# A change to a kernel

A Trainium2 kernel in raw Bass. Each change is traced through the code before it is run; then its result is given, and at the end why.

## The inputs

From the reference program:

~~~python
kernel_name = 'mk_gnn_resnorm_d2_gnn_r32_673f43'
_drawn_inputs = setup_inputs
def setup_inputs(seed: int=0):
    np.random.seed(seed)
    _w = jnp.asarray
    def _rec_inputs():
        import jax
        import jax.numpy as jnp
        _gk = jax.random.key(seed)
        x = 0.5001 + 0.2887 * jax.random.normal(jax.random.fold_in(_gk, 1), (3125, 128), jnp.float32)
        _s = jax.random.randint(jax.random.fold_in(_gk, 2), (50000,), 0, 3125, jnp.int32)
        _d = jax.random.randint(jax.random.fold_in(_gk, 3), (50000,), 0, 3125, jnp.int32)
        _loop = jnp.arange(3125, dtype=jnp.int32)
        src = jnp.concatenate([_s, _d, _loop])
        dst = jnp.concatenate([_d, _s, _loop])
        _o = jnp.argsort(dst, stable=True)
        src = src[_o]
        dst = dst[_o]
        edge_type_9 = jax.random.randint(jax.random.fold_in(_gk, 12), (103125,), 0, 9, jnp.int32)
        return (x, src, dst, edge_type_9)
    x, src, dst, edge_type_9 = _rec_inputs()
    def _L0_gnn_setup():
        import jax, jax.numpy as jnp
        import numpy as np
        N_NODES = 50000
        HIDDEN = 128
        N_REL = 9
        N_LAYERS = 3
        N_EDGES = 18750
        key = jax.random.key(seed)
        k1, k2, k3, k4, k5 = jax.random.split(key, 5)
        edge_index = jax.random.randint(k1, (2, N_EDGES), 0, N_NODES, dtype=jnp.int64 if jax.config.jax_enable_x64 else jnp.int32)
        edge_type = jax.random.randint(k2, (N_EDGES,), 0, N_REL, dtype=edge_index.dtype)
        embeddings = jax.random.uniform(k3, (N_NODES, HIDDEN), dtype=jnp.float32)
        weights = jax.random.uniform(k4, (N_LAYERS, N_REL, HIDDEN, HIDDEN), dtype=jnp.float32)
        biases = jax.random.uniform(k5, (N_LAYERS, N_REL, HIDDEN), dtype=jnp.float32)
        return {'edge_index': edge_index, 'edge_type': edge_type, 'embeddings': embeddings, 'weights': weights, 'biases': biases}
    _L0_gnn_all = _L0_gnn_setup()
    _L0_gnn_in = {k: v for k, v in _L0_gnn_all.items() if k in ('weights', 'biases')}
    del _L0_gnn_all
    def _L1_gnn_setup():
        import jax, jax.numpy as jnp
        import numpy as np
        N_NODES = 1250
        N_EDGES = 20000
        D_FEAT = 128
        key = jax.random.key(seed)
        k1, k2, k3, k4 = jax.random.split(key, 4)
        x = jax.random.normal(k1, (N_NODES, D_FEAT), dtype=jnp.float32)
        beta = jax.random.uniform(k2, (1,), dtype=jnp.float32)
        row = jax.random.randint(k3, (N_EDGES,), 0, N_NODES)
        col = (row + 1 + jax.random.randint(k4, (N_EDGES,), 0, N_NODES - 1)) % N_NODES
        edge_index = jnp.stack([row, col]).astype(jnp.int64)
        return {'x': x, 'beta': beta, 'edge_index': edge_index}
    _L1_gnn_all = _L1_gnn_setup()
    _L1_gnn_in = {k: v for k, v in _L1_gnn_all.items() if k in ('beta',)}
    del _L1_gnn_all
    return {'x': x, 'src': src, 'dst': dst, 'edge_type_9': edge_type_9, 'L0_gnn_weights': _L0_gnn_in['weights'], 'L0_gnn_biases': _L0_gnn_in['biases'], 'L1_gnn_beta': _L1_gnn_in['beta']}
def setup_inputs(seed=0):
    import zlib
    import numpy as np
    out = dict(_drawn_inputs(seed))
    spreads = {}
    factors = {}
    for name, (base, spread) in spreads.items():
        noise = np.random.default_rng([zlib.crc32(name.encode()), seed]).standard_normal(out[name].shape)
        drawn = base * np.exp(spread * noise) if base else spread * noise
        out[name] = jnp.asarray(drawn.astype(out[name].dtype))
    for name, factor in factors.items():
        out[name] = (out[name] * factor).astype(out[name].dtype)
    return out
~~~

## The kernel

This version passes the check below. Parts that the changes do not touch are left out, as marked.

~~~python
from contextlib import ExitStack
import concourse.bass as bass
from concourse import mybir
F32 = mybir.dt.float32
BF16 = mybir.dt.bfloat16
F16 = mybir.dt.float16
I32 = mybir.dt.int32
I16 = mybir.dt.int16
ALU = mybir.AluOpType
ACT = mybir.ActivationFunctionType
AX = mybir.AxisListType
P = 128
U = 8
HALF = 4
G = 2
# ... lines 16 to 22 stand in the diff
def gnn_program(nc, x, src, dst, edge_type, weights, biases, beta, out):
    N, D = x.shape
    E = src.shape[0]
    L, R = weights.shape[0], weights.shape[1]
    NB = -(-N // P)
    NP = NB * P
    LAST = N - (NB - 1) * P
    RF = R * D
    ET = -(-E // (P * U)) * U
    FULL = E // ET
    REST = E - FULL * ET
    assert D == P and FULL == P - 1 and G == 2
    NK = NB + 1
    PAD_ROW = NB * P
    NT = -(-(E + NB * (P - 1)) // (P * U)) * U
    GP = G * P
    NA = -(-(E + NB * (GP - 1)) // GP * G // U) * U
    NG = NA // G
    TW = NA + RING
    assert (E + NB * (P - 1)) // P <= NT and (E + NB * (GP - 1)) // GP * G <= NA and NT % (2 * U) == 0
    INVALID = 64
    assert NB < INVALID
    SG = HALF // G
    SR = RING // HALF
    NS = NA // HALF
# ... lines 48 to 54 stand in the diff
    BLOCK_MUL = -(-(1 << BLOCK_SHIFT) // NB)
    assert CP <= REST and EP % U == 0 and U == 2 * KR and HW <= 512 and NT <= 1 << DIGIT
    assert R * NP < 1 << ROW_BIT and ROW_BIT + 7 <= 2 * DIGIT
    assert all(b * BLOCK_MUL >> BLOCK_SHIFT == b // NB for b in range(R * NB))
    HL = 2 * D + 4
    G3 = 3 * D
    XC = RF // G3
    XB = 5
    XBANKS = [7, 0, 1, 2, 3]
    XU = 5
    assert NB % XU == 0 and RF % G3 == 0
    XN = NB // XU
    HC = -(-NG // P)
    BANKS = -(-NP // 512)
    PIECES = [[(c, max(512 * c, i * XU * P), min(512 * (c + 1), (i + 1) * XU * P)) for c in range(BANKS)
               if max(512 * c, i * XU * P) < min(512 * (c + 1), (i + 1) * XU * P)] for i in range(XN)]
    FREE = [-(-min(512 * (c + 1), NP) // (XU * P)) for c in range(BANKS)]
    assert BANKS == 7 and HC * P <= 512
    table = nc.dram_tensor("scattered_edges", (P * NT, 1), I32, kind="Internal").ap()
    xt = nc.dram_tensor("x_of_type", (R * NP, D), F32, kind="Internal").ap()
    yt = nc.dram_tensor("attended_rows", (NP, HL), F32, kind="Internal").ap()
    with ExitStack() as ctx:
        def sb(name, shape, dt=F32):
            return ctx.enter_context(nc.sbuf_tensor(name, shape, dt))
        def sem(name):
            return ctx.enter_context(nc.semaphore(name))
        nodes = sb("nodes", [P, NB, D])
        wsb = sb("wsb", [P, L * R, D])
        bias = sb("bias", [P, L * RF])
        hT = sb("hT", [P, NP])
        ident = sb("ident", [P, P])
        maskb = sb("maskb", [P, P], BF16)
# ... lines 87 to 92 stand in the diff
        blk = sb("blk", [P, TW])
        iota_g = sb("iota_g", [P, NG])
        iota_h = sb("iota_h", [P, HC])
        endcol = sb("endcol", [P, 4])
        lastg = sb("lastg", [P, HC, NB])
        nogrp = sb("nogrp", [P, NB])
        fresh = sb("fresh", [P, NG])
        hist = sb("hist", [P, NG + 1])
        blkc = sb("blkc", [P, NG], I32)
        blka = sb("blka", [P, NG], I32)
        betab = sb("betab", [P, 1])
        idx = sb("idx", [P, RING], I32)
        oh = sb("oh", [P, U, P])
        sm = sb("sm", [P, 12, NK])
        smi = sb("smi", [P, 2, NK], I32)
        wide = sb("wide", [P, TW])
        blkt = sb("blkt", [P, NT], I32)
        words = sb("words", [P, NB + NA])
        shift = sb("shift", [P, NG, G])
        REGION = 25 * 1024
        region = sb("region", [P, REGION])
        used = [0]
        def part(words, dt=F32):
            a = region[:, used[0]:used[0] + words]
            used[0] += words
            assert used[0] <= REGION, used[0]
            return a if dt == F32 else a.bitcast(dt)
# ... lines 120 to 126 stand in the diff
        word = part(ET, I32)
        iota_s = part(NT // 2, F16)
        used[0] = NK * ET // 2
        cols = part((EP + KR) * 4)
        few = part(2 * KR * 4).rearrange("p (h w) -> p h w", h=2)
        oh_q = part(KR * P, F16).rearrange("p (u d q) -> p u d q", u=KR, d=2)
# ... lines 133 to 141 stand in the diff
        xst = part(XU * RF).rearrange("p (u w) -> p u w", u=XU)
        used[0] = 0
        gat = part(RING * HL).rearrange("p (u w) -> p u w", u=RING)
        rows = part(NB * HL).rearrange("p (b w) -> p b w", b=NB)
        acc = part(NB * (D + 1)).rearrange("p (b w) -> p b w", b=NB)
        gt = part(2 * GP2).rearrange("p (s w) -> p s w", s=2)
        yb = part(2 * SG * P).rearrange("p (s w) -> p s w", s=2)
        neg = part(GP2, BF16).rearrange("p (s w) -> p s w", s=2)
        pr = part(2 * GP2).rearrange("p (s w) -> p s w", s=2)
        pt = part(2 * GP2).rearrange("p (s w) -> p s w", s=2)
        ntm = part(2 * SG).rearrange("p (s w) -> p s w", s=2)
        old = part(2 * SG).rearrange("p (s w) -> p s w", s=2)
        dif = part(2 * SG).rearrange("p (s w) -> p s w", s=2)
# ... lines 155 to 160 stand in the diff
        lastm = sb("lastm", [P, NB])
        fold = sb("fold", [P, 4, NB])
        ps = ctx.enter_context(nc.psum_tensor("ps", [P, 8, 512], F32))
        agg = ps[:, 0:7, :].rearrange("p k n -> p (k n)")
        s_edges = sem("s_edges")
        s_const = sem("s_const")
        s_pool = sem("s_pool")
        s_d = sem("s_d")
# ... lines 169 to 176 stand in the diff
        s_srt = sem("s_srt")
        s_feat = sem("s_feat")
        s_hb = sem("s_hb")
        s_mv = sem("s_mv")
        s_xm = sem("s_xm")
        s_xe = sem("s_xe")
        s_xd = [sem(f"s_xd{u}") for u in range(XU)]
# ... lines 184 to 208 left out
        marks = {}
        block = ctx.enter_context(nc.Block())
        def block_of(eng, offsets, k, most, n=SG):
            return nc.values_load_multi_w_load_instructions(
                offsets[0:1, bass.ds(k * n, n)], engines=[eng.engine], min_val=0, max_val=most)[1]
        def reg_wait(eng, s, value):
            eng.wait_ge(s, value)
            eng.nop(nofuse=True)
        def store_x(eng, i, u):
            xv = xt.rearrange("(r n) d -> n r d", r=R)
            eng.dma_start(xv[bass.ds(i * (XU * P) + u * P, P), :, :],
                          xst[:, u, :].rearrange("p (r d) -> p r d", r=R)).then_inc(s_xd[u], 16)
        @block.vector
        def _(dve):
            steps = [0]
            def step(ins, mark=None):
                steps[0] += 1
                ins.then_inc(s_d, 1)
                dve.wait_ge(s_d, steps[0])
                if mark:
                    marks[mark] = steps[0]
            dve.sem_inc(s_used, U)
            dve.sem_inc(s_put, KR)
            dve.sem_inc(s_pv, SR)
# ... lines 233 to 249 stand in the diff
            step(nc_.tensor_tensor(posi, srci, posi, ALU.add))
            step(nc_.scalar_tensor_tensor(out=word, in0=typei, scalar=float(NP), in1=dsti,
                                          op0=ALU.mult, op1=ALU.add))
# ... lines 253 to 258 stand in the diff
            eqf = eq.rearrange("p b t -> p (b t)")
            step(nc_.tensor_tensor_scan(cum.rearrange("p b t -> p (b t)"), eqf, eqf, 0.0,
                                        ALU.add, ALU.bypass))
            ends, cnt, prev, pre, tot, til, te, ts, off = (sm[:, i, :] for i in range(9))
            step(nc_.tensor_copy(ends, cum[:, :, ET - 1]))
            step(nc_.memset(prev[:, 0:1], 0.0))
            step(nc_.tensor_copy(prev[:, 1:NK], ends[:, 0:NK - 1]))
            step(nc_.tensor_tensor(cnt, ends, prev, ALU.subtract), "counts")
            dve.wait_ge(s_t, 2)
            step(nc_.tensor_copy(pre, ps[:, 0, 0:NK]))
            step(nc_.tensor_copy(tot, ps[:, 1, 0:NK]), "totals")
# ... lines 270 to 280 left out
            def place(lo, n):
                def term(b):
                    nc_.scalar_tensor_tensor(out=tmps[b % 3][:, 0:n], in0=cum[:, b, lo:lo + n],
                                             scalar=off[:, b:b + 1], in1=eq[:, b, lo:lo + n],
                                             op0=ALU.add, op1=ALU.mult).then_inc(s_d, 1)
                    steps[0] += 1
                term(0)
                for b in range(NK):
# ... lines 289 to 291 left out
                    dve.wait_ge(s_d, before)
                    nc_.tensor_tensor(pos[:, lo:lo + n], pos[:, lo:lo + n], tmps[b % 3][:, 0:n],
                                      ALU.add).then_inc(s_d, 1)
                    steps[0] += 1
                dve.wait_ge(s_d, steps[0])
# ... lines 297 to 311 left out
            for n, a in enumerate((tg, te, odd)):
                step(nc_.tensor_tensor_reduce(out=sm[:, 11, :], in0=ident[:, 0:NK], in1=a, scale=1.0, scalar=0.0,
# ... lines 314 to 316 left out
            past_g, move, past_t = rowf[:, 0:NG], blk[:, 0:NG], gix[:, 0:NT].bitcast(F32)
# ... lines 318 to 322 left out
            dve.wait_ge(s_t, 3)
            bg = hist[:, 1:NG + 1]
            step(nc_.tensor_copy(bg, ps[:, 7, 0:NG]))
            nc_.tensor_scalar(blkc[:, :], bg, float(P), None, ALU.mult)
            nc_.tensor_scalar(blka[:, :], bg, float(D + 1), None, ALU.mult)
            for n in range(2):
                nc_.tensor_scalar(blkt[:, n * HW:(n + 1) * HW], ps[:, 5 + n, 0:HW], float(P), None, ALU.mult)
            nc_.memset(hist[:, 0:1], BIG)
# ... lines 331 to 336 stand in the diff
            nc_.tensor_scalar(parts[2], word[:, CP:ET], DIGIT, None, ALU.arith_shift_right)
            step(nc_.tensor_scalar(parts[3], word[:, CP:ET], (1 << DIGIT) - 1, None, ALU.bitwise_and))
# ... lines 339 to 345 stand in the diff
            with dve.Fori(0, EP // U) as i:
                for u in range(U):
                    h, k = u // KR, u % KR
                    if k == 0:
                        dve.wait_ge(s_few, i * 2 + (h + 1))
# ... lines 351 to 356 left out
                    if k == 1:
                        reg_wait(dve, s_cell, i * U + u)
                        take_few(1 - h, i * U + (h + 1) * KR)
            dve.wait_ge(s_put, KR + EP)
            for n in range(2):
                nc_.tensor_copy(wide[:, n * HW:(n + 1) * HW], ps[:, n, 0:HW]).then_inc(s_d, 1)
            steps[0] += 2
            dve.wait_ge(s_d, steps[0])
            for n in range(2):
                ins = nc_.scalar_tensor_tensor(out=wide[:, n * HW:(n + 1) * HW], in0=wide[:, n * HW:(n + 1) * HW],
# ... lines 367 to 378 left out
            def move_tiles(i):
                reg_wait(dve, s_mv, i * 2 + 1)
# ... lines 381 to 383 left out
                reg_wait(dve, s_mv, i * 2 + 2)
                nc_.tensor_tensor(wide[:, 0:NA], wide[:, 0:NA], blk[:, 0:NA], ALU.add).then_inc(s_mv, 1)
            def find_nodes():
                g, v, w = blk[:, 0:NA].bitcast(I32), tab[:, :], nix[:, 0:NA]
                dve.wait_ge(s_mv, 2 * (NB + 1) + 1)
                step(nc_.tensor_scalar(g, wide[:, 0:NA], -1.0, None, ALU.add))
                step(nc_.tensor_scalar(v, g, ROW_BIT, None, ALU.arith_shift_right))
                nc_.tensor_copy(wide[:, 0:NA], v)
                step(nc_.tensor_scalar(g, g, (1 << ROW_BIT) - 1, None, ALU.bitwise_and))
                step(nc_.tensor_scalar(g, g, float(R * NP - 1), None, ALU.min))
# ... lines 394 to 397 left out
                                              op0=ALU.mult, op1=ALU.add))
            def put_idx(source, lo, h):
                nc_.tensor_copy(idx[:, h * HALF:(h + 1) * HALF],
                                source[:, bass.ds(lo, HALF)]).then_inc(s_idx, 1)
# ... lines 402 to 432 stand in the diff
                    step(nc_.tensor_tensor(fresh[:, 1:NG], bg[:, 1:NG], bg[:, 0:NG - 1], ALU.not_equal))
                    nc_.memset(fresh[:, 0:1], BIG)
                    step(nc_.tensor_scalar(fresh[:, 1:NG], fresh[:, 1:NG], 2 * BIG, -BIG, ALU.mult, ALU.add))
                    read_table()
                put_idx(gix, 0, 0)
                put_idx(gix, HALF, 1)
                if l == 0:
                    nc_.memset(wide[:, 0:NA], 0.0).then_inc(s_mv, 1)
                if l == 1:
                    find_nodes()
                def match(i, moving):
                    for u in range(U):
                        dve.wait_ge(s_used, i * U + (NT * l + u + 1))
                        nc_.tensor_scalar(oh[:, u, :], iota_r[:, :], rowf[:, bass.ds(i * U + u, 1)], None,
                                          ALU.is_equal).then_inc(s_oh, 1)
                        if u % HALF == HALF - 1:
                            reg_wait(dve, s_used, i * U + (U + NT * l + u + 1))
# ... lines 450 to 453 left out
                if moves:
                    with dve.Fori(0, moves) as i:
                        match(i, True)
                with dve.Fori(moves, NT // U) as i:
                    match(i, False)
            dve.wait_ge(s_used, U + NT * L)
            for i in range(XN):
                for c, lo, hi in PIECES[i]:
                    ins = nc_.tensor_copy(hT[:, lo:hi], agg[:, lo:hi])
                ins.then_inc(s_feat, 1)
            def moments(z, b):
                return nc_.bn_stats(stats[:, b, :], z[:, b, :])
            def gather_moments():
# ... lines 467 to 473 stand in the diff
                dve.wait_ge(s_t, T0 + b // 4 + 1)
                ins = nc_.tensor_tensor(nodes[:, b:b + n, :].rearrange("p b d -> p (b d)"),
                                        nodes[:, b:b + n, :].rearrange("p b d -> p (b d)"),
                                        ps[:, b // 4, 0:n * P], ALU.add)
            step(ins, "added")
            for b in range(NB):
                ins = moments(nodes, b)
            step(ins)
            gather_moments()
            dev, rt = sm[:, 9, 0:NB], sm[:, 10, 0:NB]
            nc_.tensor_scalar(rt, mv[:, :, 1], float(D), None, ALU.mult)
# ... lines 485 to 489 left out
            for b in range(NB):
                ins = nc_.tensor_scalar(rows[:, b, D:2 * D], nodes[:, b, :], mv[:, b, 0:1], mv[:, b, 1:2],
                                        ALU.subtract, ALU.mult)
                if b % XU == XU - 1:
                    ins.then_inc(s_pl, 1)
# ... lines 495 to 511 left out
            for b in range(0, NB, 4):
                n = min(4, NB - b)
                dve.wait_ge(s_t, T0 + 7 + b // 4 + 1)
                ins = nc_.tensor_scalar(hT[:, b * P:(b + n) * P], ps[:, b // 4, 0:n * P], betab[:, 0:1],
# ... lines 516 to 524 left out
            def attend_step(k, j, on):
# ... lines 526 to 537 left out
                if 4 in on:
# ... lines 539 to 542 left out
                    reg_wait(dve, s_pv, v + (SR + 1))
# ... lines 544 to 548 left out
                if 4 in on:
                    reg_wait(dve, s_ac, v * SG + 1)
                    fold(1)
                if 0 in on:
                    reg_wait(dve, s_mx, k + 1)
# ... lines 554 to 557 left out
                    if later or j >= 2:
                        reg_wait(dve, s_tr, k - 1)
                    put_idx(nix, k * HALF + 4 * HALF, (j + 4) % SR)
                    reg_wait(dve, s_nm, k + 1)
                    nc_.tensor_tensor(old[:, s, :], hist[:, bass.ds(k * SG, SG)],
                                      fresh[:, bass.ds(k * SG, SG)], ALU.max).then_inc(s_od, 1)
                    if later or j >= 2:
                        dve.wait_ge(s_sl, k - 1)
                    reg_wait(dve, s_od, k + 1)
# ... lines 567 to 574 left out
            dve.wait_ge(s_t, T0 + 7 + 7 + 2)
# ... lines 576 to 588 left out
            for i in range(XN + 1):
                if i < XN:
                    dve.wait_ge(s_se, i + 1)
                    for b in range(i * XU, (i + 1) * XU):
                        ins = nc_.scalar_tensor_tensor(out=fin[:, b, :], in0=acc[:, b, 0:D],
                                                       scalar=w_acc[:, b:b + 1], in1=fin[:, b, :],
                                                       op0=ALU.mult, op1=ALU.add)
                    ins.then_inc(s_d, 1)
                    steps[0] += 1
                if i:
                    dve.wait_ge(s_d, steps[0] - (i < XN))
                    for b in range((i - 1) * XU, i * XU):
                        ins = moments(fin, b)
            step(ins)
# ... lines 603 to 606 left out
            for b in range(NB):
                ins = nc_.tensor_scalar(fin[:, b, :], fin[:, b, :], mv[:, b, 0:1], mv[:, b, 1:2],
                                        ALU.subtract, ALU.mult)
                if b % XU == XU - 1:
                    ins.then_inc(s_res, 1)
        @block.sync
# ... lines 613 to 619 stand in the diff
            sp.dma_start(nodes[0:LAST, NB - 1, :], x[(NB - 1) * P:N, :]).then_inc(s_const, 16)
            sp.dma_start(nodes[LAST:P, NB - 1, :], x[0:P - LAST, :]).then_inc(s_const, 16)
            sp.dma_start(wsb[:, :, :], weights.rearrange("l r e f -> e (l r) f")).then_inc(s_const, 16)
            sp.dma_start(bias[:, :], biases.rearrange("l r f -> (l r f)").partition_broadcast(P)).then_inc(s_const, 16)
            sp.dma_start(betab[:, :], beta.partition_broadcast(P)).then_inc(s_const, 16)
# ... lines 625 to 648 stand in the diff
                sp.wait_ge(s_un, i + 1)
                sp.dma_start(yv[:, i * XU:(i + 1) * XU, :], rows[:, i * XU:(i + 1) * XU, :]).then_inc(s_yt, 16)
            for i in range(XN):
                sp.wait_ge(s_res, i + 1)
                lo, hi = i * XU, min((i + 1) * XU, NB - 1)
                sp.dma_start(out[lo * P:hi * P, :].rearrange("(b p) d -> p b d", p=P),
                             fin[:, lo:hi, :]).then_inc(s_out, 16)
            sp.dma_start(out[(NB - 1) * P:N, :], fin[0:LAST, NB - 1, :]).then_inc(s_out, 16)
            sp.wait_ge(s_out, 16 * (XN + 1))
        @block.gpsimd
        def _(pool):
            nc_ = pool
            nc_.memset(ident[:, :], 0.0).then_inc(s_pool, 1)
            nc_.memset(ltri, 1.0).then_inc(s_pool, 1)
            nc_.memset(ones, 1.0).then_inc(s_pool, 1)
# ... lines 664 to 669 left out
            nc_.iota(iota_s, pattern=[[1, NT]], base=0, channel_multiplier=0,
                     allow_small_or_imprecise_dtypes=True).then_inc(s_pool, 1)
            pool.wait_ge(s_pool, 7)
            nc_.affine_select(out=ident[:, :], in_=ident[:, :], compare_op=ALU.not_equal, fill=1.0, base=0,
                              pattern=[[-1, P]], channel_multiplier=1).then_inc(s_pool, 1)
            nc_.affine_select(out=ltri, in_=ltri, compare_op=ALU.is_gt, fill=0.0, base=0,
                              pattern=[[1, P]], channel_multiplier=-1).then_inc(s_pool, 1)
# ... lines 677 to 697 stand in the diff
                            pool.wait_ge(s_idx, i * (U // HALF) + (l * (NT // HALF + 2) + u // HALF + 1))
                            reg_wait(pool, s_used, i * U + (NT * l + u + HALF))
                        gather(xt, grow, u)
            pool.wait_ge(s_yt, 16 * XN)
            for q in range(LEAD):
                pool.wait_ge(s_idx, L * (NT // HALF + 2) + q + 1)
# ... lines 704 to 706 left out
            with pool.Fori(0, (NS - LEAD) // SR) as i:
                for q in range(LEAD, LEAD + SR):
                    pool.wait_ge(s_idx, i * SR + (L * (NT // HALF + 2) + q + 1))
                    reg_wait(pool, s_pv, i * SR + (q + 1))
                    for u in range(HALF):
                        gather(yt, gat, (q * HALF + u) % RING)
# ... lines 713 to 721 stand in the diff
            for n in range(2):
                pe.matmul(ps[:, 5 + n, 0:HW], ones[0:NB - 1, :], past_t[0:NB - 1, n * HW:(n + 1) * HW],
                          start=True, stop=True)
            pe.matmul(ps[:, 4, 0:NG], ones[0:NB, :], blk[0:NB, 0:NG], start=True, stop=True).then_inc(s_t, 1)
            def turn(source, ready=None):
                for b in range(NB):
                    if ready and b % 4 == 0:
                        ready(b // 4)
                    mm = pe.transpose(ps[:, b // 4, (b % 4) * P:(b % 4 + 1) * P], source(b), ident[:, :])
                    if b % 4 == 3 or b == NB - 1:
                        mm.then_inc(s_t, 1)
            pe.wait_ge(s_d, marks["totals"])
            for c in range(4):
                pe.matmul(ps[:, c, :], zerob[:, 0:P], zerob[:, :], start=True, stop=False,
                          skip_group_check=True)
            with pe.Fori(0, EP // U) as i:
                for u in range(U):
                    k = u % KR
                    pe.wait_ge(s_cell, i * U + (u + 1))
                    for d in range(2):
                        for n in range(2):
                            mm = pe.matmul(ps[:, 2 * d + n, 0:HW], oh_q[:, k, d, :],
# ... lines 744 to 765 stand in the diff
                with pe.Fori(0, NT // U) as i:
                    for u in range(U):
                        if u % HALF == 0:
                            bs = block_of(pe, blkt, i * (U // HALF) + u // HALF, (NB - 1) * P, HALF)
                        pe.wait_ge(s_g[u], i * 16 + 16 * (NT // U * l + 1))
# ... lines 771 to 777 stand in the diff
            def attend_step(k, j, on):
                s = j % 2
                later = k is not j
                if 0 in on:
                    for t in range(HALF):
                        slot, turns = (j * HALF + t) % RING, j // SR
                        landed = 16 * (NT // U * L if slot < U else 0) + 16 * turns + 16
# ... lines 785 to 787 left out
                    for t in range(HALF):
                        mm = pe.transpose(ps[:, s, t * P:(t + 1) * P], gat[:, (j * HALF + t) % RING, 0:D],
                                          ident[:, :])
                    mm.then_inc(s_tr, 1)
                if 2 in on:
# ... lines 793 to 796 left out
                    for t in range(HALF):
                        mm = pe.transpose(ps[:, 4 + s, t * P:(t + 1) * P], pr[:, s, t * P:(t + 1) * P],
                                          ident[:, :])
                    mm.then_inc(s_pt, 1)
                if 3 in on:
# ... lines 802 to 805 left out
                    for t in range(HALF):
                        g = t // G
                        mm = pe.matmul(ps[:, 7 - s, g * GP:g * GP + D + 1],
# ... lines 809 to 811 left out
                    mm.then_inc(s_pv, 1)
                if 0 in on:
# ... lines 814 to 818 left out
                    for g in range(SG):
                        pe.matmul(ps[:, 2 + s, g * GP:(g + 1) * GP], yb[:, s, g * P:(g + 1) * P],
                                  gt[:, s, g * GP:(g + 1) * GP], start=True, stop=False)
                        for t in range(g * G, (g + 1) * G):
                            mm = pe.matmul(ps[:, 2 + s, t * P:(t + 1) * P], neg[:, s, t * P:(t + 1) * P],
                                           maskb[:, :], start=False, stop=(t % G == G - 1))
                    mm.then_inc(s_sc, 1)
            for k in range(LEAD):
                attend_step(k, k, [t for t in (0, 2, 3) if k >= t])
            with pe.Fori(0, (NS - LEAD) // SR) as loop:
# ... lines 829 to 835 left out
            for c, n in enumerate(widths):
                mm = pe.transpose(ps[0:n, 0, c * P:(c + 1) * P], hist[:, 1 + c * P:1 + c * P + n], ident[:, :])
            mm.then_inc(s_t, 1)
            pe.wait_ge(s_a, 2)
            for c, n in enumerate(widths):
                mm = pe.matmul(ps[:, 1, 0:NB], gt[0:n, 0, c * P:(c + 1) * P], lastg[0:n, c, :],
                               start=(c == 0), stop=(c == HC - 1))
# ... lines 843 to 858 stand in the diff
            for i in range(XN):
                act.wait_ge(s_pl, i + 1)
                for b in range(i * XU, (i + 1) * XU):
                    ins = act.activation(rows[:, b, 0:D], rows[:, b, D:2 * D], ACT.Copy,
                                         scale=sm[:, 10, b:b + 1])
                ins.then_inc(s_un, 1)
            act.wait_ge(s_d, marks["turned"])
            def attend_step(k, j, on):
                s = j % 2
                later = k is not j
                if 0 in on:
                    bs = block_of(act, blkc, k, (NB - 1) * P)
                    if later or j >= 2:
                        reg_wait(act, s_sc, k - 1)
                    for g in range(SG):
                        ins = act.copy(yb[:, s, g * P:(g + 1) * P], hT[:, bass.ds(bs[g], P)])
                    ins.then_inc(s_yb, 1)
                    act.wait_ge(s_tr, k + 1)
                    act.activation(gt[:, s, :], ps[:, s, :], ACT.Copy).then_inc(s_gt, 1)
                if 2 in on:
# ... lines 879 to 882 left out
                    act.activation(pt[:, s, :], ps[:, 4 + s, :], ACT.Copy).then_inc(s_pc, 1)
                if 1 in on:
# ... lines 885 to 887 left out
                    reg_wait(act, s_nm, v + 1)
                    for g in range(SG):
                        ins = act.activation(pr[:, 1 - s, g * GP:(g + 1) * GP],
                                             ps[:, 3 - s, g * GP:(g + 1) * GP], ACT.Exp,
                                             bias=hist[:, bass.ds(v * SG + (g + 1), 1)])
                    ins.then_inc(s_ex, 1)
# ... lines 894 to 898 left out
                attend_step(k, k, [t for t in (0, 1, 2) if k >= t])
            with act.Fori(0, (NS - LEAD) // SR) as i:
                for j in range(LEAD, LEAD + SR):
                    attend_step(i * SR + j, j, [0, 1, 2])
# ... lines 903 to 909 stand in the diff
            act.wait_ge(s_d, marks["weights"])
            act.activation(fold[:, 1:3, :], fold[:, 1:3, :], ACT.Exp).then_inc(s_a, 1)
            act.wait_ge(s_d, marks["shares"])
            for i in range(XN):
                for b in range(i * XU, (i + 1) * XU):
                    ins = act.activation(fin[:, b, :], rows[:, b, D:2 * D], ACT.Copy, scale=fold[:, 2, b:b + 1])
                ins.then_inc(s_se, 1)
            act.wait_ge(s_d, marks["var2"])
# ... lines 918 to 935 left out
~~~

## The check

Each version is built for the chip and then run in the instruction-level simulator with its race detector on. The run must end, and the outputs must be finite and agree with the reference within bounds. A version can fail by a data race, a semaphore race, a deadlock, NaN or inf, wrong values, a read of memory that it has not written, or a refusal by the build. The simulator fills memory that was never written with NaN and refuses most reads of bytes that still belong to an earlier tile.

## Change 1, to the kernel above

~~~diff
--- before.py
+++ after.py
@@ -16,7 +16,7 @@
 RING = 24
 BIG = 1.0e30
 EPS = 1e-05
-SCAT = 16
+X0 = 6
 KR = 4
 ROW_BIT = 15
 DIGIT = 11
@@ -48,7 +48,7 @@
     LEAD = NS % SR + SR
     GP2 = SG * GP
     assert SG == 2 and RING % HALF == 0 and NA % HALF == 0 and SR % 2 == 0 and LEAD % 2 == 0
-    CP = (ET // 2 + SCAT) // SCAT * SCAT
+    CP = 288
     EP = ET - CP
     HW = NT // 2
     BLOCK_SHIFT = 10
@@ -87,6 +87,7 @@
         zerob = sb("zerob", [P, 512], BF16)
         iota_r = sb("iota_r", [P, P])
         tab = sb("tab", [P, NA], I32)
+        x0st = sb("x0st", [P, X0 - 2, 3 * D])
         gix = sb("gix", [P, TW], I32)
         nix = sb("nix", [P, TW], I32)
         rowf = sb("rowf", [P, TW])
@@ -120,7 +121,6 @@
         eq = part(NK * ET // 2, BF16).rearrange("p (b t) -> p b t", b=NK)
         cum = part(NK * ET // 2, I16).rearrange("p (b t) -> p b t", b=NK)
         pay = part(CP * 2, I32).rearrange("p (t w) -> p t w", w=2)
-        sring = part(SCAT * 2, I32).rearrange("p (t w) -> p t w", w=2)
         keyb = part(ET // 2, BF16)
         pos = part(ET)
         posi = part(ET, I32)
@@ -133,9 +133,11 @@
         oh_s = part(KR * NT // 2, F16).rearrange("p (u s) -> p u s", u=KR)
         assert used[0] <= NK * ET
         most = max(CP, EP)
-        tmps = (blk[:, 0:most], blk[:, most:2 * most], wide[:, 0:most], wide[:, most:2 * most])
-        assert 2 * most <= TW
-        srci, dsti, typei = (hT[:, n * ET:(n + 1) * ET].bitcast(I32) for n in range(3))
+        tmps = (blk[:, 0:most], wide[:, 0:most], rowf[:, 0:most], tab[:, 0:most].bitcast(F32))
+        assert most <= NA
+        srci = nix[:, 0:ET]
+        dsti = shift[:, :, :].rearrange("p g n -> p (g n)")[:, 0:ET].bitcast(I32)
+        typei = words[:, 0:ET].bitcast(I32)
         used[0] = 0
         grow = part(U * D).rearrange("p (u d) -> p u d", u=U)
         hblk = part(XU * P).rearrange("p (u d) -> p u d", u=XU)
@@ -155,6 +157,8 @@
         scl = part(SR * SG).rearrange("p (s w) -> p s w", s=SR)
         fin = part(NB * D).rearrange("p (b w) -> p b w", b=NB)
         ltri, ones = oh[:, 0, :], oh[:, 1, :]
+        spare = oh[:, 2:8, :].rearrange("p u d -> p (u d)")
+        x0 = [x0st[:, q, :] for q in range(X0 - 2)] + [spare[:, 0:G3], spare[:, G3:2 * G3]]
         stats = sb("stats", [P, NB, 6])
         mv = sb("mv", [P, NB, 2])
         selfm = sb("selfm", [P, NB])
@@ -169,8 +173,12 @@
         s_a = sem("s_a")
         s_t = sem("s_t")
         s_fill = sem("s_fill")
-        s_sidx = [sem(f"s_sidx{h}") for h in range(2)]
-        s_scat = [sem(f"s_scat{u}") for u in range(SCAT)]
+        s_scat = sem("s_scat")
+        s_x0t = sem("s_x0t")
+        s_x0c = sem("s_x0c")
+        s_x0m = sem("s_x0m")
+        s_x0e = sem("s_x0e")
+        s_x0d = [sem(f"s_x0d{u}") for u in range(X0)]
         s_few = sem("s_few")
         s_cell = sem("s_cell")
         s_put = sem("s_put")
@@ -233,17 +241,15 @@
             dve.sem_inc(s_xe, XB)
             dve.sem_inc(s_xm, XU * XC)
             nc_ = dve
-            step(nc_.memset(srci, PAD_ROW))
-            step(nc_.memset(dsti, 0))
-            step(nc_.memset(typei, 0), "cleared")
+            nc_.memset(srci[:, REST:ET], PAD_ROW)
+            nc_.memset(dsti[:, REST:ET], 0)
+            step(nc_.memset(typei[:, REST:ET], 0), "cleared")
             nc_.memset(zerob[:, :], 0.0)
-            nc_.memset(words[:, 0:NB], 0.0)
-            nc_.memset(words[:, NB + NT:NB + NA], 0.0)
             step(nc_.memset(wide[:, NA:TW], -1.0))
             step(nc_.memset(gix[:, NT:TW], 0))
             step(nc_.memset(nix[:, NA:TW], 0))
             step(nc_.memset(tab[:, :], 0), "filler")
-            dve.wait_ge(s_edges, 96)
+            dve.wait_ge(s_edges, 3 * 48)
             step(nc_.tensor_scalar(posi, srci, 7, None, ALU.arith_shift_right))
             step(nc_.tensor_copy(keyb, posi))
             step(nc_.tensor_scalar(posi, posi, float(NB - 1), -float(P), ALU.min, ALU.mult))
@@ -253,6 +259,8 @@
             step(nc_.scalar_tensor_tensor(out=word, in0=posi, scalar=float(1 << ROW_BIT), in1=word,
                                           op0=ALU.mult, op1=ALU.add))
             step(nc_.tensor_scalar(word, word, 1.0, None, ALU.add))
+            nc_.memset(words[:, 0:NB], 0.0)
+            nc_.memset(words[:, NB + NT:NB + NA], 0.0)
             for b in range(NK):
                 ins = nc_.tensor_scalar(eq[:, b, :], keyb, float(b), None, ALU.is_equal)
             step(ins)
@@ -331,6 +339,7 @@
             nc_.tensor_copy(gix[:, 0:NG], ps[:, 4, 0:NG])
             step(nc_.tensor_scalar(shift[:, :, 1], ps[:, 4, 0:NG], -1.0, float(NB), ALU.mult, ALU.add))
             place(CP, EP)
+            dve.wait_ge(s_fill, 16)
             parts = [t.bitcast(I32)[:, 0:EP] for t in tmps]
             nc_.tensor_scalar(parts[0], posi[:, CP:ET], P - 1, None, ALU.bitwise_and)
             nc_.tensor_scalar(parts[1], posi[:, CP:ET], 7, None, ALU.arith_shift_right)
@@ -339,7 +348,7 @@
             nc_.memset(cols[:, 4 * EP:], 0.0)
             for n in range(4):
                 ins = nc_.tensor_copy(cols[:, 0:4 * EP].rearrange("p (t w) -> p t w", w=4)[:, :, n], parts[n])
-            step(ins)
+            step(ins, "columns")
             def take_few(h, t):
                 nc_.tensor_copy(few[:, h, :], cols[:, bass.ds(t * 4, KR * 4)]).then_inc(s_few, 1)
             take_few(0, 0)
@@ -402,31 +411,26 @@
             for l in range(L):
                 if l:
                     dve.wait_ge(s_used, U + NT * l)
-                for i in range(XN):
-                    for c, lo, hi in PIECES[i]:
-                        if l == 0:
-                            dve.wait_ge(s_t, 3 + c + 1)
-                            ins = nc_.tensor_copy(hT[:, lo:hi], agg[:, lo:hi])
-                        else:
+                    for i in range(XN):
+                        for c, lo, hi in PIECES[i]:
                             ins = nc_.tensor_scalar(hT[:, lo:hi], agg[:, lo:hi], 0.0, None, ALU.max)
-                    ins.then_inc(s_feat, 1)
-                if l == 0:
-                    dve.wait_ge(s_const, 96)
+                        ins.then_inc(s_feat, 1)
                 def take_x(i, first):
                     for u in range(XU):
                         if not first:
-                            reg_wait(dve, s_xd[u], i * 16 + 16 * (NB // XU) * l)
+                            reg_wait(dve, s_xd[u], i * 16 + 16 * (NB // XU) * (l - 1))
                         for c in range(XC):
-                            dve.wait_ge(s_xm, i * (XU * XC) + (XU * XC + NB * XC * l + u * XC + c + 1))
+                            dve.wait_ge(s_xm, i * (XU * XC) + (XU * XC + NB * XC * (l - 1) + u * XC + c + 1))
                             nc_.tensor_tensor(xst[:, u, c * G3:(c + 1) * G3], ps[:, XBANKS[(u * XC + c) % XB], 0:G3],
                                               bias[:, l * RF + c * G3:l * RF + (c + 1) * G3],
                                               ALU.add).then_inc(s_xe, 1)
+                if l > 1:
+                    for u in range(XU):
+                        dve.wait_ge(s_xd[u], 16 * (NB // XU) * (l - 1))
                 if l:
-                    for u in range(XU):
-                        dve.wait_ge(s_xd[u], 16 * (NB // XU) * l)
-                take_x(0, True)
-                with dve.Fori(1, NB // XU) as i:
-                    take_x(i, False)
+                    take_x(0, True)
+                    with dve.Fori(1, NB // XU) as i:
+                        take_x(i, False)
                 if l == 0:
                     step(nc_.tensor_scalar(nix[:, 0:NG], gix[:, 0:NG], INVALID - 1, None, ALU.bitwise_and))
                     step(nc_.tensor_scalar(shift[:, :, 0], nix[:, 0:NG], -1.0, float(NB), ALU.mult, ALU.add))
@@ -467,7 +471,7 @@
                 for b in range(NB):
                     ins = nc_.bn_aggr(mv[:, b, :], stats[:, b, :])
                 step(ins)
-            T0 = 3 + 7
+            T0 = 3
             nc_.memset(rows[:, :, 2 * D:HL], 1.0)
             for b in range(0, NB, 4):
                 n = min(4, NB - b)
@@ -613,7 +617,8 @@
         def _(sp):
             sp.wait_ge(s_d, marks["cleared"])
             for a, t in ((src, srci), (dst, dsti), (edge_type, typei)):
-                sp.dma_start(t[0:FULL, :], a[0:FULL * ET].rearrange("(p t) -> p t", t=ET)).then_inc(s_edges, 16)
+                for lo, hi in ((0, 112), (112, FULL)):
+                    sp.dma_start(t[lo:hi, :], a[lo * ET:hi * ET].rearrange("(p t) -> p t", t=ET)).then_inc(s_edges, 16)
                 sp.dma_start(t[FULL:P, 0:REST], a[FULL * ET:E].rearrange("(p t) -> p t", p=1)).then_inc(s_edges, 16)
             sp.dma_start(nodes[:, 0:NB - 1, :],
                          x[0:(NB - 1) * P, :].rearrange("(b p) d -> p b d", p=P)).then_inc(s_const, 16)
@@ -625,24 +630,19 @@
             sp.wait_ge(s_d, marks["filler"])
             cells = table.rearrange("(p t) w -> p (t w)", p=P)
             sp.dma_start(cells, tab[:, 0:NT]).then_inc(s_fill, 16)
-            sp.wait_ge(s_d, marks["cells"])
-            for h in range(2):
-                sp.dma_start(sring[:, h * SCAT // 2:(h + 1) * SCAT // 2, :],
-                             pay[:, h * SCAT // 2:(h + 1) * SCAT // 2, :]).then_inc(s_sidx[h], 16)
-            with sp.Fori(0, CP // SCAT - 1) as i:
-                for h in range(2):
-                    for u in range(h * SCAT // 2, (h + 1) * SCAT // 2):
-                        reg_wait(sp, s_scat[u], i * 16 + 16)
-                    sp.dma_start(sring[:, h * SCAT // 2:(h + 1) * SCAT // 2, :],
-                                 pay[:, bass.ds(i * SCAT + (SCAT + h * SCAT // 2), SCAT // 2), :]
-                                 ).then_inc(s_sidx[h], 16)
-            for u in range(SCAT):
-                sp.wait_ge(s_scat[u], 16 * (CP // SCAT))
+            xv = xt.rearrange("(r n) d -> n r d", r=R)
+            for q in range(NB * XC):
+                b, c = q // XC, q % XC
+                sp.wait_ge(s_x0e, q + 1)
+                sp.dma_start(xv[b * P:(b + 1) * P, 3 * c:3 * c + 3, :],
+                             x0[q % X0].rearrange("p (r d) -> p r d", r=3)).then_inc(s_x0d[q % X0], 16)
+            sp.wait_ge(s_d, marks["columns"])
+            sp.wait_ge(s_scat, 16 * CP)
             sp.dma_start(tab[:, 0:NT], cells).then_inc(s_srt, 16)
             for l in range(1, L):
                 with sp.Fori(0, NB // XU) as i:
                     for u in range(XU):
-                        sp.wait_ge(s_xe, i * (XU * XC) + (XB + NB * XC * l + (u + 1) * XC))
+                        sp.wait_ge(s_xe, i * (XU * XC) + (XB + NB * XC * (l - 1) + (u + 1) * XC))
                         store_x(sp, i, u)
             yv = yt.rearrange("(b p) w -> p b w", p=P)
             for i in range(XN):
@@ -677,21 +677,23 @@
             pool.wait_ge(s_pool, 9)
             nc_.tensor_scalar(maskb[:, :], ident[:, :], -BIG, None, ALU.mult).then_inc(s_pool, 1)
             pool.wait_ge(s_fill, 16)
-            with pool.Fori(0, CP // SCAT) as i:
-                for u in range(SCAT):
-                    if u % (SCAT // 2) == 0:
-                        reg_wait(pool, s_sidx[u * 2 // SCAT], i * 16 + 16)
-                    pool.indirect_dma_start(
-                        out=table, out_offset=bass.IndirectOffsetOnAxis(ap=sring[:, u, 1:2], axis=0),
-                        in_=sring[:, u, 0:1], in_offset=None).then_inc(s_scat[u], 16)
+            pool.wait_ge(s_d, marks["cells"])
+            for t in range(CP):
+                pool.indirect_dma_start(
+                    out=table, out_offset=bass.IndirectOffsetOnAxis(ap=pay[:, t, 1:2], axis=0),
+                    in_=pay[:, t, 0:1], in_offset=None).then_inc(s_scat, 16)
             def gather(source, to, slot):
                 pool.indirect_dma_start(
                     out=to[:, slot, :], out_offset=None, in_=source,
                     in_offset=bass.IndirectOffsetOnAxis(ap=idx[:, slot:slot + 1], axis=0),
                 ).then_inc(s_g[slot], 16)
             for l in range(L):
-                for u in range(XU):
-                    pool.wait_ge(s_xd[u], 16 * (NB // XU) * (l + 1))
+                if l == 0:
+                    for u in range(X0):
+                        pool.wait_ge(s_x0d[u], 16 * (-(-(NB * XC - u) // X0)))
+                else:
+                    for u in range(XU):
+                        pool.wait_ge(s_xd[u], 16 * (NB // XU) * l)
                 with pool.Fori(0, NT // U) as i:
                     for u in range(U):
                         if u % HALF == 0:
@@ -713,9 +715,36 @@
         @block.tensor
         def _(pe):
             pe.wait_ge(s_pool, 10)
-            pe.wait_ge(s_d, marks["counts"])
-            pe.matmul(ps[:, 0, 0:NK], ltri, sm[:, 1, :], start=True, stop=True).then_inc(s_t, 1)
-            pe.matmul(ps[:, 1, 0:NK], ones, sm[:, 1, :], start=True, stop=True).then_inc(s_t, 1)
+            pe.wait_ge(s_const, 96)
+            def count_edges():
+                pe.wait_ge(s_d, marks["counts"])
+                pe.matmul(ps[:, 0, 0:NK], ltri, sm[:, 1, :], start=True, stop=True).then_inc(s_t, 1)
+                pe.matmul(ps[:, 1, 0:NK], ones, sm[:, 1, :], start=True, stop=True).then_inc(s_t, 1)
+            def turn_nodes(c):
+                if c >= 2:
+                    pe.wait_ge(s_x0c, c - 1)
+                for b in range(4 * c, min(4 * c + 4, NB)):
+                    mm = pe.transpose(ps[:, 2 + c % 2, (b % 4) * P:(b % 4 + 1) * P], nodes[:, b, :], ident[:, :])
+                mm.then_inc(s_x0t, 1)
+            def first_x(b):
+                pe.wait_ge(s_x0c, b // 4 + 1)
+                for c in range(XC):
+                    q = b * XC + c
+                    if q >= 4:
+                        pe.wait_ge(s_x0e, q - 3)
+                    pe.matmul(ps[:, 4 + q % 4, 0:G3], ones[0:1, :], bias[0:1, c * G3:(c + 1) * G3],
+                              start=True, stop=False)
+                    pe.matmul(ps[:, 4 + q % 4, 0:G3], hT[:, b * P:(b + 1) * P],
+                              wsb[:, 3 * c:3 * c + 3, :].rearrange("p r d -> p (r d)"),
+                              start=False, stop=True).then_inc(s_x0m, 1)
+            turn_nodes(0)
+            for b in range(NB):
+                if b % 4 == 0 and b // 4 + 1 < BANKS:
+                    turn_nodes(b // 4 + 1)
+                if b == 12:
+                    count_edges()
+                first_x(b)
+            pe.wait_ge(s_x0e, NB * XC)
             pe.wait_ge(s_d, marks["past"])
             pe.matmul(ps[:, 7, 0:NG], ones[0:NB - 1, :], rowf[0:NB - 1, 0:NG], start=True, stop=True)
             past_t = gix[:, 0:NT].bitcast(F32)
@@ -744,22 +773,23 @@
                                            oh_s[:, k, n * HW:(n + 1) * HW], start=False, stop=False,
                                            skip_group_check=True)
                     mm.then_inc(s_put, 1)
-            pe.wait_ge(s_const, 96)
             pe.wait_ge(s_d, marks["digits"])
-            turn(lambda b: nodes[:, b, :])
             for l in range(L):
-                with pe.Fori(0, NB // XU) as i:
+                def transform(i):
                     for u in range(XU):
-                        pe.wait_ge(s_hb, i * XU + (NB * l + u + 1))
+                        pe.wait_ge(s_hb, i * XU + (NB * (l - 1) + u + 1))
                         for c in range(XC):
                             q = u * XC + c
-                            pe.wait_ge(s_xe, i * (XU * XC) + (NB * XC * l + q + 1))
+                            pe.wait_ge(s_xe, i * (XU * XC) + (NB * XC * (l - 1) + q + 1))
                             if 0 < q < XB:
-                                pe.wait_ge(s_feat, XN * l + FREE[XBANKS[q]])
+                                pe.wait_ge(s_feat, XN * (l - 1) + FREE[XBANKS[q]])
                             pe.matmul(ps[:, XBANKS[q % XB], 0:G3], hblk[:, u, :],
                                       wsb[:, l * R + 3 * c:l * R + 3 * c + 3, :].rearrange("p r d -> p (r d)"),
                                       start=True, stop=True).then_inc(s_xm, 1)
-                pe.wait_ge(s_xe, XB + NB * XC * (l + 1))
+                if l:
+                    with pe.Fori(0, NB // XU) as i:
+                        transform(i)
+                    pe.wait_ge(s_xe, XB + NB * XC * l)
                 for c in range(7):
                     pe.matmul(ps[:, c, :], zerob[:, 0:P], zerob[:, :], start=True, stop=False,
                               skip_group_check=True)
@@ -771,7 +801,7 @@
                         pe.wait_ge(s_oh, i * U + (NT * l + u + 1))
                         pe.matmul(agg[:, bass.ds(bs[u % HALF], P)], grow[:, u, :], oh[:, u, :], start=False,
                                   stop=False, skip_group_check=True).then_inc(s_used, 1)
-            turn(lambda b: hT[:, b * P:(b + 1) * P], lambda c: pe.wait_ge(s_feat, XN * L + FREE[c]))
+            turn(lambda b: hT[:, b * P:(b + 1) * P], lambda c: pe.wait_ge(s_feat, XN * (L - 1) + FREE[c]))
             pe.wait_ge(s_d, marks["added"])
             turn(lambda b: rows[:, b, 0:D], lambda c: pe.wait_ge(s_un, FREE[c]))
             pe.wait_ge(s_d, marks["turned"])
@@ -843,16 +873,24 @@
             mm.then_inc(s_t, 1)
         @block.scalar
         def _(act):
-            for l in range(L):
+            def copy_turned(c):
+                act.wait_ge(s_x0t, c + 1)
+                n = min(4, NB - 4 * c)
+                act.copy(hT[:, 4 * c * P:(4 * c + n) * P], ps[:, 2 + c % 2, 0:n * P]).then_inc(s_x0c, 1)
+            copy_turned(0)
+            for q in range(NB * XC):
+                if q % (4 * XC) == 0 and q // (4 * XC) + 1 < BANKS:
+                    copy_turned(q // (4 * XC) + 1)
+                act.wait_ge(s_x0m, q + 1)
+                if q >= X0:
+                    act.wait_ge(s_x0d[q % X0], 16 * (q // X0))
+                act.copy(x0[q % X0], ps[:, 4 + q % 4, 0:G3]).then_inc(s_x0e, 1)
+            for l in range(1, L):
                 with act.Fori(0, NB // XU) as i:
-                    reg_wait(act, s_feat, i + (XN * l + 1))
+                    reg_wait(act, s_feat, i + (XN * (l - 1) + 1))
                     for u in range(XU):
-                        reg_wait(act, s_xm, i * (XU * XC) + (NB * XC * l + (u + 1) * XC))
+                        reg_wait(act, s_xm, i * (XU * XC) + (NB * XC * (l - 1) + (u + 1) * XC))
                         act.copy(hblk[:, u, :], hT[:, bass.ds(i * (XU * P) + u * P, P)]).then_inc(s_hb, 1)
-                    if l == 0:
-                        for u in range(XU):
-                            reg_wait(act, s_xe, i * (XU * XC) + (XB + (u + 1) * XC))
-                            store_x(act, i, u)
             act.wait_ge(s_d, marks["var0"])
             act.activation(sm[:, 9:11, 0:NB], sm[:, 9:11, 0:NB], ACT.Sqrt).then_inc(s_a, 1)
             act.wait_ge(s_d, marks["lengths"])
@@ -903,7 +941,7 @@
             for k in range(NS, NS + 2):
                 attend_step(k, k - NS + LEAD + 2 * SR, [t for t in (1, 2) if k - t < NS])
             act.wait_ge(s_sc, NS)
-            act.wait_ge(s_t, 3 + 7 + 7 + 7 + 1)
+            act.wait_ge(s_t, 3 + 7 + 7 + 1)
             rest = NG - (HC - 1) * P
             act.copy(gt[:, 0, 0:(HC - 1) * P], ps[:, 0, 0:(HC - 1) * P])
             act.copy(gt[0:rest, 0, (HC - 1) * P:HC * P], ps[0:rest, 0, (HC - 1) * P:HC * P]).then_inc(s_a, 1)
~~~

### Trace

1. Hunks in order.
- `SCAT` goes and `X0 = 6` comes; `CP` changes from 416 to 288.
- `x0st` is new SBUF and `sring` goes.
- `tmps` become `blk`, `wide`, `rowf`, `tab`. The edge arrays move from `hT` to `nix`, `shift`, `words`.
- `x0` takes four slots of `x0st` plus two inside `oh[:, 2:8]`. `s_scat` becomes one semaphore, and `s_x0t/c/m/e/d` are new.
- DVE: the clears shrink, the `words` memsets move, an `s_fill` wait and a "columns" mark appear, the layer 0 feature and x work goes along with the `s_const` wait, and `T0` becomes 3.
- SP: split edge loads, 75 x0 stores, then the table reload. Pool: 288 unrolled scatters, and `s_x0d` waits.
- PE: x0 transposes in banks 2 and 3, products in banks 4 to 7, `l-1` offsets. ACT: the matching copies, and `s_t` total 18.

2. Sizes. NB=25, ET=808, REST=509, NT=832, NA=856, NG=428, TW=880, XC=3, G3=384. CP=288 gives EP=520, which is 65*8, and 288 <= 509. The region runs 21008+576+404+3*808+416=24828 <= 25600. The overlay from 10504 adds 2096+32+512+1664 and reaches 14808 <= 21008.

3. SBUF bytes per partition. nodes, wsb, bias, hT give 53248; ident, maskb, zerob, iota_r 2304; tab 3424; x0st 6144; gix, nix, rowf, blk, wide 17600. iota_g, fresh, hist, blkc, blka come to 8564; oh 4096; blkt, words, shift 10276; sm and smi 1456. The small ones from iota_h to betab and idx take 632, stats to fold 1400, and the region 102400. The sum is 211544 against about 208 KiB. Rounding each tensor up to 32 bytes adds about 330, so it still fits. Lines 184 to 208 are left out.

4. Edge arrays. `srci` is nix columns 0..807 and the filler writes 856..879. `dsti` flattens shift to 856 columns and uses 808. `typei` is words 0..807; `nc_.memset(words[:, 0:NB], 0.0)` now follows the stepped last op on `word`, so the type reads have finished. Padding columns 509..807 are cleared before SP passes "cleared", and rows 0..126 are then loaded in full. Row 127 gets 0..508. Each array has three DMAs, 48 increments, and the wait is 144. All bytes have a writer.

5. Temporaries. Could `rowf` as tmps[2] destroy `past_g`? PE reads `rowf` before its third `s_t` increment, and DVE waits `s_t` 3 before `place(CP, EP)`. Could `parts[3]` overwrite `tab` while the fill DMA reads it? `dve.wait_ge(s_fill, 16)` stands before it, and the reload of `tab` waits for "columns". Both are closed.

6. Scatters. The only wait on `s_scat` is for 16*288=4608, the full total, so no partial count can satisfy it. The fill is ordered by `s_fill` and `pay` by "cells". All indices belong to real edges since CP <= REST.

7. PE/ACT start. `turn_nodes(0)`, then at b=0 `turn_nodes(1)`; `first_x(0)` needs `s_x0c` 1, from `copy_turned(0)`. ACT at q=0 needs `s_x0t` 2, already issued. Middle: at b=16 `turn_nodes(5)` needs `s_x0c` 4, given at q=24. ACT at q=48 needs `s_x0t` 6, and PE issues that after q=47, which needed only `s_x0e` 44. Last: b=24 needs `s_x0c` 7, given at q=60. At b=12 `count_edges` waits only for DVE's edge work, which needs nothing from x0. No cycle appears.

8. PSUM. q=4 reuses bank 4 after `s_x0e` 1, and q=74 uses bank 6 after `s_x0e` 71. Transposes alternate banks 2 and 3 behind `s_x0c`. Counts sit in banks 0 and 1. The past matmuls in 4 to 7 follow `pe.wait_ge(s_x0e, NB * XC)`. The bias matmul has start=True and the product start=False in the same bank, which fits the accumulation rule. ones[0:1] against bias[0:1] gives the bias on all 128 rows.

9. Removed waits. DVE loses `s_const` 96. PE waits on it first, and DVE's `s_t` waits follow PE, so bias, nodes and betab are ordered through PE.

10. Counts. For l=1, `s_xe` starts at XB=5 and SP's first wait is 5+3=8, three evacuations. `s_feat` reaches 10 over layers 1 and 2; the last turn uses 10+FREE. `s_t` is 3, then 7, then 7, then 1, giving 18 at ACT. `T0`=3 agrees. Pool's layer 1 wait is 80 per `s_xd[u]`, five stores each.

11. Slots in `oh`. Slot 4 is `spare[:, 0:G3]`, i.e. oh[:, 2..4]; slot 5 is oh[:, 5..7]. Who orders the SP store that reads them before DVE rewrites `oh`? Slot 4 carries q=4,10,...,70, twelve stores, final count 192. ACT's last wait on it, at q=70, is 16*11=176 and covers q=64. Only Pool waits for 192, before its layer 0 gathers.

12. DVE at l=0, i=0: `dve.wait_ge(s_used, i * U + (NT * l + u + 1))` asks for 1..4 for u=0..3, and the opening `dve.sem_inc(s_used, U)` already made it 8. It writes oh[:, 2, :] and oh[:, 3, :] at once. Only after u=3 does `reg_wait` ask for 12, which needs PE, hence a gather, hence Pool's `s_x0d` waits. So oh[:, 4..7] are ordered and oh[:, 2..3] are not, on this path.

13. Does another path order them? PE's `s_x0e` 75 and then `s_t` 3 prove ACT's writes done, not the store's read. SP issues the `tab` reload after the stores, and `s_srt` may reach DVE in the left-out lines, but those cannot name the new `s_x0d`. The Trainium skill's DMA page says completion is not FIFO per issuing engine, so `s_srt` says nothing certain of store q=70. `put_idx` before the match goes from DVE to Pool, not back. Store q=70 reading oh[:, 2:4] and DVE's write have no completion order.

14. Weighing. Space, counts, PSUM and deadlock checks close. The remaining fault is a write after read on oh[:, 2..3] against the last slot 4 store. In time the store ends long before, so values should be right; a detector working by ordering should report it. It could be hidden if the detector treats one queue's DMAs as ordered through `s_srt`. The forecast is a data race, with moderate confidence.

Verdict before the run: it fails with a data race (chance of passing: 40 in 100).

### Result

The version passed the check. It also gave the right result on a Trainium2 chip.

## Why change 1 passed

A near version failed with a data race:

~~~text
RaceCondition: Single-core race (core 0)
WRITE(tab) without proper synchronization with prior op READ(tab) which is DVE instruction #205, but this WRITE is only synchronized with DVE instructions through #117. The current op is SDMA packets on HWDGE queue of SP (qSPDynamicHW) engines 0,1,2,3,4,5,6,7,8,9,10,11,12,13,14,15 (#91 on engine 0).
Prior Instruction I-368 : DVE TensorCopy out=[dt.float32@region_set+10507:[[25600, 128], [4, 520]]] in=[dt.int32@tab_set:[[856, 128], [1, 520]]]  update:S[s_d]++1
[cut]
~~~

From that version to this one:

~~~diff
--- before.py
+++ after.py
@@ -349,5 +349,5 @@
             for n in range(4):
                 ins = nc_.tensor_copy(cols[:, 0:4 * EP].rearrange("p (t w) -> p t w", w=4)[:, :, n], parts[n])
-            step(ins)
+            step(ins, "columns")
             def take_few(h, t):
                 nc_.tensor_copy(few[:, h, :], cols[:, bass.ds(t * 4, KR * 4)]).then_inc(s_few, 1)
@@ -637,4 +637,5 @@
                 sp.dma_start(xv[b * P:(b + 1) * P, 3 * c:3 * c + 3, :],
                              x0[q % X0].rearrange("p (r d) -> p r d", r=3)).then_inc(s_x0d[q % X0], 16)
+            sp.wait_ge(s_d, marks["columns"])
             sp.wait_ge(s_scat, 16 * CP)
             sp.dma_start(tab[:, 0:NT], cells).then_inc(s_srt, 16)
~~~

The place that the near version breaks is `tab`. The change makes it scratch: `tab[:, 0:most].bitcast(F32)` becomes the fourth of `tmps`. `place` uses only `tmps[b % 3]`, so after the opening memset DVE first writes it as `parts[3]`, after `dve.wait_ge(s_fill, 16)`, when the fill DMA has finished reading it. The column copy then reads it, and SP later reloads the sorted table into the same bytes.

SP's `sp.wait_ge(s_scat, 16 * CP)` covers the Pool scatters. These start from "cells", before DVE's column work, so it says nothing about that copy. `sp.wait_ge(s_d, marks["columns"])` does, because `step(ins, "columns")` marks the last of the four in-order copies.

The near version lacks the mark and the wait. Its message names the pair: READ(tab) by I-368, a TensorCopy of 520 elements (EP) to `region` offset 10507 with step 4, against the SP queue's write. `cols` starts at 26*808/2 = 10504, so 10507 is column n=3. DVE was covered only through #117, likely the "cells" mark.

In the earlier kernel the temporaries lay in `blk` and `wide`, so this pair did not exist. That is a code fact; the rule that completion must be waited for is the message's.

The trace in hindsight. Step 13 went wrong, and step 14 built the forecast on it by calling the pair on oh[:, 2..3] a remaining fault. Step 12 holds as far as it goes, since it speaks only of the `s_used` path. Step 13 held that "`s_srt` says nothing certain of store q=70", from the DMA page's warning on completion order. That warning concerns a later k = 1 DMA after a k = 16 one. The same page says each engine's semaphore increment lands only after every earlier write from that engine. Both the x0 stores and `sp.dma_start(tab[:, 0:NT], cells)` have 128 partitions outermost, so both use 16 engines, and SP issues the reload last. A full `s_srt` therefore proves store q=70 done. It also needs DVE to wait on `s_srt` before the match; that wait is not printed, though the table contents that feed `rowf` require it. Step 13 raised this path, then dropped it because it could not "name the new `s_x0d`", which is not needed.

Step 5 closed the real risk correctly but gave no account of why `s_scat` alone is insufficient. The other recounted numbers (24828, 14808, 4608, 192, 176, 18) hold.

To carry over. When a buffer that a DMA reloads is also made scratch, check that the reload waits for the last scratch read, not only for the DMAs that fill its source. Before calling two DMAs of one queue unordered, compare their engine counts k: a later full count with k = 16 covers an earlier k = 16 transfer.
